# Message stage of the second graph layer: filter and message buffers moved into the gather ring's space, batched place loads and message stores on the GpSimd queue, and shared load semaphores

A Trainium2 kernel in raw Bass, reviewed for correctness before it was run.

## The reference

~~~python
import numpy as np
import jax
import jax.numpy as jnp
def _softmax(x, axis=-1):
    return jax.nn.softmax(x, axis=axis)
def _gelu(x):
    return jax.nn.gelu(x, approximate=True)
def _silu(x):
    return jax.nn.silu(x)
def _sigmoid(x):
    return jax.nn.sigmoid(x)
def _layernorm(x, axis=-1, eps=1e-05):
    m = jnp.mean(x, axis=axis, keepdims=True)
    v = jnp.var(x, axis=axis, keepdims=True)
    return (x - m) / jnp.sqrt(v + eps)
def _scatter_add(tgt, idx, src, axis=0):
    return tgt.at[idx].add(src)
def _segment_sum(src, seg, n):
    return jax.ops.segment_sum(src, seg, n)
kernel_name = 'mk_gnn_resnorm_d4_gnn_r8_ded740'
def setup_inputs(seed: int=0):
    np.random.seed(seed)
    _w = jnp.asarray
    def _rec_inputs():
        import jax
        import jax.numpy as jnp
        _gk = jax.random.key(seed)
        x = -0.0003713 + 1 * jax.random.normal(jax.random.fold_in(_gk, 1), (6250, 128), jnp.float32)
        src = jax.random.randint(jax.random.fold_in(_gk, 2), (100000,), 0, 6250, jnp.int32)
        dst = jax.random.randint(jax.random.fold_in(_gk, 3), (100000,), 0, 6250, jnp.int32)
        _o = jnp.argsort(dst, stable=True)
        src = src[_o]
        dst = dst[_o]
        edge_attr_128 = -8.16379e-05 + 0.999858 * jax.random.normal(jax.random.fold_in(_gk, 11), (100000, 128), jnp.float32)
        edge_attr_64 = -5.16925e-05 + 1.00005 * jax.random.normal(jax.random.fold_in(_gk, 12), (100000, 64), jnp.float32)
        return (x, src, dst, edge_attr_128, edge_attr_64)
    x, src, dst, edge_attr_128, edge_attr_64 = _rec_inputs()
    def _L0_gnn_setup():
        import jax, jax.numpy as jnp
        import numpy as np
        NEG_SLOPE = 0.2
        key = jax.random.key(seed)
        ks = jax.random.split(key, 10)
        N, E, D, ED = (12500, 200000, 128, 64)
        x = jax.random.normal(ks[0], (N, D), dtype=jnp.float32)
        edge_index = jax.random.randint(ks[1], (2, E), 0, N, dtype=jnp.int32)
        edge_attr = jax.random.normal(ks[2], (E, ED), dtype=jnp.float32)
        s = 1.0 / np.sqrt(D)
        W = jax.random.normal(ks[3], (D, D), dtype=jnp.float32) * s
        att_src = jax.random.normal(ks[4], (D,), dtype=jnp.float32) * s
        att_dst = jax.random.normal(ks[5], (D,), dtype=jnp.float32) * s
        bias = jnp.zeros((D,), dtype=jnp.float32)
        We = jax.random.normal(ks[6], (ED, D), dtype=jnp.float32) / np.sqrt(ED)
        be = jnp.zeros((D,), dtype=jnp.float32)
        return {'x': x, 'edge_index': edge_index, 'edge_attr': edge_attr, 'W': W, 'att_src': att_src, 'att_dst': att_dst, 'bias': bias, 'We': We, 'be': be}
    _L0_gnn_all = _L0_gnn_setup()
    _L0_gnn_in = {k: v for k, v in _L0_gnn_all.items() if k in ('W', 'att_src', 'att_dst', 'bias', 'We', 'be')}
    del _L0_gnn_all
    def _L1_gnn_setup():
        import jax, jax.numpy as jnp
        import numpy as np
        LOG2 = 0.6931471824645996
        def ssp(x):
            return jax.nn.softplus(x) - LOG2
        N, M, F = (6250, 100000, 128)
        key = jax.random.key(seed)
        ks = jax.random.split(key, 12)
        def glorot(k, shape):
            lim = np.sqrt(6.0 / (shape[0] + shape[1])).astype(np.float32)
            return jax.random.uniform(k, shape, jnp.float32, -lim, lim)
        return {'node': jax.random.normal(ks[0], (N, F), jnp.float32), 'edge': jax.random.normal(ks[1], (M, F), jnp.float32), 'edge_index': jax.random.randint(ks[2], (2, M), 0, N, jnp.int32), 'Wn': glorot(ks[3], (F, 128)), 'We1': glorot(ks[4], (F, 128)), 'be1': jnp.zeros((128,), jnp.float32), 'We2': glorot(ks[5], (128, 128)), 'be2': jnp.zeros((128,), jnp.float32), 'W2': glorot(ks[6], (128, 128)), 'b2': jnp.zeros((128,), jnp.float32), 'W3': glorot(ks[7], (128, 128)), 'b3': jnp.zeros((128,), jnp.float32)}
    _L1_gnn_all = _L1_gnn_setup()
    _L1_gnn_in = {k: v for k, v in _L1_gnn_all.items() if k in ('Wn', 'We1', 'be1', 'We2', 'be2', 'W2', 'b2', 'W3', 'b3')}
    del _L1_gnn_all
    def _L2_gnn_setup():
        import jax, jax.numpy as jnp
        import numpy as np
        N_NODES = 12500
        key = jax.random.key(seed)
        k1, k2, k3 = jax.random.split(key, 3)
        x = jax.random.normal(k1, (N_NODES, 128), dtype=jnp.float32)
        edge_index = jax.random.randint(k2, (2, 200000), 0, N_NODES, dtype=jnp.int64)
        W = jax.random.normal(k3, (128, 128), dtype=jnp.float32) * 0.05
        b = jnp.zeros((128,), dtype=jnp.float32)
        return {'x': x, 'edge_index': edge_index, 'W': W, 'b': b}
    _L2_gnn_all = _L2_gnn_setup()
    _L2_gnn_in = {k: v for k, v in _L2_gnn_all.items() if k in ('W', 'b')}
    del _L2_gnn_all
    def _L3_gnn_setup():
        import jax, jax.numpy as jnp
        import numpy as np
        N_NODES = 1250
        N_EDGES = 80000
        D_IN = 128
        D_HID = 128
        key = jax.random.key(seed)
        k_x, k_e, k_w1, k_w2 = jax.random.split(key, 4)
        x = jax.random.normal(k_x, (N_NODES, D_IN), dtype=jnp.float32)
        edge_index = jax.random.randint(k_e, (2, N_EDGES), 0, N_NODES, dtype=jnp.int32)
        s1 = 1.0 / np.sqrt(D_IN)
        s2 = 1.0 / np.sqrt(D_HID)
        W1 = jax.random.normal(k_w1, (D_IN, D_HID), dtype=jnp.float32) * s1
        b1 = jnp.zeros((D_HID,), dtype=jnp.float32)
        W2 = jax.random.normal(k_w2, (D_HID, D_HID), dtype=jnp.float32) * s2
        b2 = jnp.zeros((D_HID,), dtype=jnp.float32)
        return {'x': x, 'edge_index': edge_index, 'W1': W1, 'b1': b1, 'W2': W2, 'b2': b2}
    _L3_gnn_all = _L3_gnn_setup()
    _L3_gnn_in = {k: v for k, v in _L3_gnn_all.items() if k in ('W1', 'b1', 'W2', 'b2')}
    del _L3_gnn_all
    return {'x': x, 'src': src, 'dst': dst, 'edge_attr_128': edge_attr_128, 'edge_attr_64': edge_attr_64, 'L0_gnn_W': _L0_gnn_in['W'], 'L0_gnn_att_src': _L0_gnn_in['att_src'], 'L0_gnn_att_dst': _L0_gnn_in['att_dst'], 'L0_gnn_bias': _L0_gnn_in['bias'], 'L0_gnn_We': _L0_gnn_in['We'], 'L0_gnn_be': _L0_gnn_in['be'], 'L1_gnn_Wn': _L1_gnn_in['Wn'], 'L1_gnn_We1': _L1_gnn_in['We1'], 'L1_gnn_be1': _L1_gnn_in['be1'], 'L1_gnn_We2': _L1_gnn_in['We2'], 'L1_gnn_be2': _L1_gnn_in['be2'], 'L1_gnn_W2': _L1_gnn_in['W2'], 'L1_gnn_b2': _L1_gnn_in['b2'], 'L1_gnn_W3': _L1_gnn_in['W3'], 'L1_gnn_b3': _L1_gnn_in['b3'], 'L2_gnn_W': _L2_gnn_in['W'], 'L2_gnn_b': _L2_gnn_in['b'], 'L3_gnn_W1': _L3_gnn_in['W1'], 'L3_gnn_b1': _L3_gnn_in['b1'], 'L3_gnn_W2': _L3_gnn_in['W2'], 'L3_gnn_b2': _L3_gnn_in['b2']}
def reference(x, src, dst, edge_attr_128, edge_attr_64, L0_gnn_W, L0_gnn_att_src, L0_gnn_att_dst, L0_gnn_bias, L0_gnn_We, L0_gnn_be, L1_gnn_Wn, L1_gnn_We1, L1_gnn_be1, L1_gnn_We2, L1_gnn_be2, L1_gnn_W2, L1_gnn_b2, L1_gnn_W3, L1_gnn_b3, L2_gnn_W, L2_gnn_b, L3_gnn_W1, L3_gnn_b1, L3_gnn_W2, L3_gnn_b2):
    import jax
    import jax.numpy as jnp
    def _L0_gnn_ref(x, edge_index, edge_attr, W, att_src, att_dst, bias, We, be):
        import jax, jax.numpy as jnp
        import numpy as np
        NEG_SLOPE = 0.2
        N = x.shape[0]
        edge_feat = edge_attr @ We + be
        h = x @ W
        loop = jnp.arange(N, dtype=edge_index.dtype)
        src = jnp.concatenate([edge_index[0], loop])
        dst = jnp.concatenate([edge_index[1], loop])
        a_s = h @ att_src
        a_d = h @ att_dst
        e = jax.nn.leaky_relu(a_s[src] + a_d[dst], NEG_SLOPE)
        seg_max = jax.ops.segment_max(e, dst, num_segments=N)
        e = jnp.exp(e - seg_max[dst])
        denom = jax.ops.segment_sum(e, dst, num_segments=N)
        alpha = e / (denom[dst] + 1e-16)
        out = jax.ops.segment_sum(h[src] * alpha[:, None], dst, num_segments=N)
        return out + bias
    def _L1_gnn_ref(node, edge, edge_index, Wn, We1, be1, We2, be2, W2, b2, W3, b3):
        import jax, jax.numpy as jnp
        import numpy as np
        LOG2 = 0.6931471824645996
        def ssp(x):
            return jax.nn.softplus(x) - LOG2
        N = node.shape[0]
        xn = node @ Wn
        f = ssp(edge @ We1 + be1)
        f = f @ We2 + be2
        msg = xn[edge_index[1]] * f
        agg = jax.ops.segment_sum(msg, edge_index[0], num_segments=N)
        h = ssp(agg @ W2 + b2)
        h = h @ W3 + b3
        return node + h
    def _L2_gnn_ref(x, edge_index, W, b):
        import jax, jax.numpy as jnp
        import numpy as np
        N_NODES = 12500
        N = x.shape[0]
        h = x @ W.T
        loops = jnp.arange(N, dtype=edge_index.dtype)
        src = jnp.concatenate([edge_index[0], loops])
        dst = jnp.concatenate([edge_index[1], loops])
        deg = jax.ops.segment_sum(jnp.ones_like(dst, dtype=h.dtype), dst, num_segments=N)
        dinv = jnp.where(deg > 0, jax.lax.rsqrt(deg), 0.0)
        norm = dinv[src] * dinv[dst]
        msgs = h[src] * norm[:, None]
        out = jax.ops.segment_sum(msgs, dst, num_segments=N)
        return out + b
    def _L3_gnn_ref(x, edge_index, W1, b1, W2, b2):
        import jax, jax.numpy as jnp
        import numpy as np
        N_NODES = 1250
        N_EDGES = 80000
        D_IN = 128
        D_HID = 128
        src = edge_index[0]
        dst = edge_index[1]
        msgs = x[src]
        agg = jax.ops.segment_sum(msgs, dst, num_segments=x.shape[0])
        h = agg + x
        h = jax.nn.relu(h @ W1 + b1)
        out = h @ W2 + b2
        return out
    edge_index = jnp.stack([src, dst])
    x = _layernorm(x + _L0_gnn_ref(x, edge_index, edge_attr_64, L0_gnn_W, L0_gnn_att_src, L0_gnn_att_dst, L0_gnn_bias, L0_gnn_We, L0_gnn_be), axis=-1)
    x = _layernorm(x + _L1_gnn_ref(x, edge_attr_128, edge_index, L1_gnn_Wn, L1_gnn_We1, L1_gnn_be1, L1_gnn_We2, L1_gnn_be2, L1_gnn_W2, L1_gnn_b2, L1_gnn_W3, L1_gnn_b3), axis=-1)
    x = _layernorm(x + _L2_gnn_ref(x, edge_index, L2_gnn_W, L2_gnn_b), axis=-1)
    x = _layernorm(x + _L3_gnn_ref(x, edge_index, L3_gnn_W1, L3_gnn_b1, L3_gnn_W2, L3_gnn_b2), axis=-1)
    return x
_drawn_inputs = setup_inputs
def setup_inputs(seed=0):
    import zlib
    import numpy as np
    out = dict(_drawn_inputs(seed))
    spreads = {'L0_gnn_bias': (0.0, 0.1),
     'L0_gnn_be': (0.0, 0.1),
     'L1_gnn_be1': (0.0, 0.1),
     'L1_gnn_be2': (0.0, 0.1),
     'L1_gnn_b2': (0.0, 0.1),
     'L1_gnn_b3': (0.0, 0.1),
     'L2_gnn_b': (0.0, 0.1),
     'L3_gnn_b1': (0.0, 0.417),
     'L3_gnn_b2': (0.0, 0.321)}
    factors = {}
    for name, (base, spread) in spreads.items():
        noise = np.random.default_rng([zlib.crc32(name.encode()), seed]).standard_normal(out[name].shape)
        drawn = base * np.exp(spread * noise) if base else spread * noise
        out[name] = jnp.asarray(drawn.astype(out[name].dtype))
    for name, factor in factors.items():
        out[name] = (out[name] * factor).astype(out[name].dtype)
    return out
~~~

## The kernel before

This version passed the check below.

Parts that the change does not touch are left out, as marked.

~~~python
from contextlib import ExitStack
import concourse.bass as bass
from concourse import mybir
F32, BF16, I32, U32 = mybir.dt.float32, mybir.dt.bfloat16, mybir.dt.int32, mybir.dt.uint32
ALU = mybir.AluOpType
ACT = mybir.ActivationFunctionType
AX = mybir.AxisListType
P = 128
N, E, D = 6250, 100000, 128
NB = -(-N // P)
LAST = N - (NB - 1) * P
FULL = (NB - 1) * P
GRP = 4
STEPS = -(-(E // P + 1 + NB - 1) // GRP) * GRP
TICKS = STEPS // GRP
SG = -(-STEPS // P)
SW = SG * P
EW = STEPS * P
LOGN = 17
PLACES = 1 << LOGN
SF = PLACES // P
LOGF = SF.bit_length() - 1
LP = -(-E // SF)
LREST = E - (LP - 1) * SF
NO_NODE = 7000
SRC_BITS, EID_BITS = 13, 17
KEY_BASE = 0x40000000
KEY_MASK = KEY_BASE - 1
PAD_KEY = 0x7F000000
SIGN = 0x80000000
BIG = float(2 ** 100)
LOG2 = 0.6931471824645996
SLOPE = 0.2
EPS = 1e-5
RT = 10
RING = RT * GRP
SPAN = 16 * GRP
ARENA_WORDS = 29900
BAD_SRC = 8000
FT = 3
CHUNKS = -(-E // P)
FTICKS = -(-CHUNKS // GRP)
EC = FTICKS * GRP * P
HR = 6
SETS = [list(range(b, min(b + GRP, NB))) for b in range(0, NB, GRP)]
NS = len(SETS)
TRIOS = [list(range(b, min(b + 3, NB))) for b in range(0, NB, 3)]
class Count:
    def __init__(self, sem):
        self.sem, self.n = sem, 0
    def __call__(self, ins):
        ins.then_inc(self.sem, 1)
        self.n += 1
        return self.n
def sort_plan():
    plan = []
    for k in range(1, LOGN + 1):
        plan.append(("flip", k))
# ... lines 59 to 62 left out
        for d in distances:
# ... lines 64 to 66 left out
            plan.append(("pair", abs(d)))
    return plan
PLAN = sort_plan()
def span(n):
    return SETS[n][0], SETS[n][-1] + 1
def width(n):
    return len(SETS[n]) * P
def run(generator):
    for _ in generator:
        pass
def weave(pieces, background, turns):
# ... lines 78 to 80 left out
    while live or any(left):
        live = [g for g in live if next(g, "end") != "end"]
        turn += 1
        for k, gen in enumerate(background):
            if left[k] and (turn % 3 == 1 or not live):
                left[k] -= 1
                next(gen, None)
def background_turns(t):
    return (1, 1 + (t % 5 == 0))
def build_program(nc, A, out):
    with ExitStack() as ctx:
        def sb(name, shape, dt=F32):
            return ctx.enter_context(nc.sbuf_tensor(name, shape, dt))
        def dram(name, shape, dt=F32):
            return nc.dram_tensor(name, shape, dt, kind="Internal").ap()
        def sem(name):
            return ctx.enter_context(nc.semaphore(name))
# ... lines 98 to 111 left out
        bank = [ctx.enter_context(nc.psum_tensor(f"bank{i}", [P, 512], F32)) for i in range(8)]
# ... lines 113 to 132 left out
        MATS = ("L0_gnn_W", "L1_gnn_Wn", "L1_gnn_We1", "L1_gnn_We2", "L1_gnn_W2", "L1_gnn_W3",
                "L2_gnn_W", "L3_gnn_W1", "L3_gnn_W2")
        ROWS = ("L0_gnn_att_src", "L0_gnn_att_dst", "L0_gnn_bias", "L1_gnn_be2", "L1_gnn_b3",
                "L2_gnn_b", "L3_gnn_b2")
        COLS = ("L1_gnn_be1", "L1_gnn_b2", "L3_gnn_b1")
# ... lines 138 to 140 left out
        WEIGHTS_IN = 16 * (len(MATS) + len(ROWS) + len(COLS))
# ... lines 142 to 211 left out
        local_row = [part([P, GRP * P], BF16) for _ in range(3)]
        edge_t = [*xt, part([P, GRP * P])]
        magn = [part([P, GRP * P]) for _ in range(2)]
        plus = [part([P, GRP * P]) for _ in range(2)]
        filters = [part([P, GRP, D]) for _ in range(2)]
        before_ring = taken[0]
        gathered = part([P, RING, D + 2])
        hot = [part([P, GRP, P]) for _ in range(2)]
        order_row, order_col, order_index, order_src = (
            gathered[:, 0, 0:P], gathered[:, 1, 0:P], gathered[0:1, 2, 0:P].bitcast(I32), gathered[0:1, 3, 0:P].bitcast(I32))
        taken[0] = 0
        res = [part([P, GRP, D]) for _ in range(4)]
        xb = [part([P, GRP, D]) for _ in range(2)]
        degree_part = part([P, SW])
        deg_t = part([P, SG, P])
        hot_copy = part([P, P], BF16)
        group_hot = part([P, SG, NB])
        xn = part([P, NB + 1, D])
        filter_in = [part([P, GRP, D]) for _ in range(FT)]
        local_in = [part([P, GRP * P], BF16) for _ in range(FT)]
        hot_n = [part([P, GRP * P]) for _ in range(2)]
        message = [part([P, GRP, D]) for _ in range(FT)]
        third_buf = [part([P, GRP * P]) for _ in range(2)]
        nmagn = [part([P, GRP * P]) for _ in range(2)]
        nplus = [part([P, GRP * P]) for _ in range(2)]
        assert taken[0] <= before_ring, (taken[0], before_ring)
        iotas = sem("iotas")
        cleared = sem("cleared")
        constants = sem("constants")
        ahead_loaded, index_loaded = sem("ahead_loaded"), sem("index_loaded")
        x_loaded, weights_loaded = sem("x_loaded"), sem("weights_loaded")
        order_made, order_moved, order_soft, row_ready, row_turned, col_made, src_in = (
            sem("order_" + n) for n in ("made", "moved", "soft", "row_ready", "row_turned", "col_made", "src_in"))
        start_out, start_in, local_made, local_out = (
            sem(n) for n in ("start_out", "start_in", "local_made", "local_out"))
        descents_made, descents_summed, keys_made = sem("descents_made"), sem("descents_summed"), sem("keys_made")
        off_bias_made, gat_w_made = sem("off_bias_made"), sem("gat_w_made")
        below_cleared = sem("below_cleared")
        counted = sem("counted")
        table_turned, table_kept, table_done, table_put = (sem("table_" + n) for n in ("turned", "kept", "done", "put"))
        gat_table_out = sem("gat_table_out")
        sort_step = [sem(f"sort_step{k}") for k in range(2)]
        sort_turned = [sem(f"sort_turned{k}") for k in range(2)]
        sort_kept = [sem(f"sort_kept{k}") for k in range(2)]
        list_sorted = sem("list_sorted")
        list_out = sem("list_out")
        offsets_summed = sem("offsets_summed")
        blocks_made = sem("blocks_made")
        starts_made = sem("starts_made")
        blk_out = sem("blk_out")
        blk_in = sem("blk_in")
        windows_in = sem("windows_in")
        win_made = sem("win_made")
        win_turned = sem("win_turned")
        win_taken = sem("win_taken")
        selfs_made, selfs_turned, selfs_kept, selfs_spread, gat_ready = (
            sem(n) for n in ("selfs_made", "selfs_turned", "selfs_kept", "selfs_spread", "gat_ready"))
        ring = [sem(f"ring{k}") for k in range(RT)]
        edge_in = [sem(f"edge_in{k}") for k in range(3)]
        f_hidden, f_log, f_plus, f_done, f_made = (
            sem("filter_" + n) for n in ("hidden", "log", "plus", "done", "made"))
        f_out = [sem(f"filter_out{k}") for k in range(2)]
        fold_made, f_zero = sem("fold_made"), sem("filter_zero")
        f_in = [sem(f"filter_in{k}") for k in range(FT)]
        m_hot, m_spread, m_made = (sem("message_" + n) for n in ("hot", "spread", "made"))
        m_out = [sem(f"message_out{k}") for k in range(FT)]
        (hot_made, hot_turned, masked, max_taken, dst_put, parts_split, drop_made, paired, pair_taken,
         edge_made, weight_made, scale_made, hot_weighted, product_done, summed) = (
            sem("gat_" + n) for n in ("hot_made", "hot_turned", "masked", "max_taken", "dst_put", "parts_split",
                                      "drop_made", "paired", "pair_taken", "edge_made", "weight_made",
                                      "scale_made", "hot_weighted", "product_done", "summed"))
        vec = sem("vector_own")
        degree_added, degree_zeroed, degree_turned, degree_kept, degree_summed, degree_rooted = (
            sem("degree_" + n) for n in ("added", "zeroed", "turned", "kept", "summed", "rooted"))
        local_row_in = [sem(f"local_row_in{k}") for k in range(3)]
        fold_done, fold_taken, gcn_w_turned, gcn_w_kept = (
            sem(n) for n in ("fold_done", "fold_taken", "gcn_w_turned", "gcn_w_kept"))
        acc_zeroed = sem("acc_zeroed")
        n1_res, n1_mean, n1_std, n1_x, n1_turned, n1_kept, n1_done, n1_rows = (
            sem("n1_" + n) for n in ("res", "mean", "std", "x", "turned", "kept", "done", "rows"))
        (n2_turned, n2_kept, n2_first, n2_log, n2_plus, n2_second, n2_res, n2_mean, n2_rstd, n2_x, n2_xturned,
         n2_xkept, n2_third, n2_rows) = (
            sem("n2_" + n) for n in ("turned", "kept", "first", "log", "plus", "second", "res", "mean", "rstd",
                                     "x", "xturned", "xkept", "third", "rows"))
        table_out = [sem(f"table{k}_out") for k in (1, 2)]
        plain_hot, plain_product, plain_summed = sem("plain_hot"), sem("plain_product"), sem("plain_summed")
        n3_mean, n3_std, n3_x, n3_acc = (sem("n3_" + n) for n in ("mean", "std", "x", "acc"))
        n4_turned, n4_kept, n4_first, n4_relu, n4_second, n4_res, n4_mean, n4_std, n4_x = (
            sem("n4_" + n) for n in ("turned", "kept", "first", "relu", "second", "res", "mean", "std", "x"))
        out_written = sem("out_written")
        IOTAS, CONSTANTS = 5, 6
        LAYERS = {"gat": 0, "cf": 1, "gcn": 2, "gin": 3}
        laps = [len(range(k, TICKS, RT)) for k in range(RT)]
        def slot(t, s=0):
            return (t % RT) * GRP + s
        def ring_value(layer, t):
            return 16 * GRP * (LAYERS[layer] * laps[t % RT] + t // RT + 1)
        def sum_place(t, s):
            return bank[4 + t % 2 + 2 * (s // 3)][:, (s % 3) * (D + 2):(s % 3) * (D + 2) + D + 1]
        def pair_place(t):
            return bank[6 + (t + 1) % 2][:, 2 * P:2 * P + 6 * GRP]
        def steps_before(at):
            return sum(2 if kind == "flip" else kind == "pair" for kind, _ in PLAN[:at])
        def vector(e):
            own = Count(vec)
            own_unsorted = Count(sem("vector_unsorted"))
            def after(n):
                e.wait_ge(vec, n)
            def make_keys(hi, lo, lo_bits, own):
                t = own(e.memset(keys[0][:, :].bitcast(I32), PAD_KEY))
                k0 = keys[0][0:LP, :]
                e.wait_ge(index_loaded, 64)
                e.wait_ge(own.sem, t)
                t = own(e.tensor_scalar(k0, hi[:, :], lo_bits, KEY_BASE, ALU.logical_shift_left, ALU.bitwise_or))
                e.wait_ge(own.sem, t)
                return own(e.tensor_tensor(k0, k0, lo, ALU.bitwise_or))
            def sort_keys(i):
                cur, n, turns, turned = 0, 0, 0, False
                step = sort_step[i]
                for kind, k in PLAN:
                    if kind == "flip":
                        base = place if k == 1 else place_x
                        if n:
                            e.wait_ge(step, n)
# ... lines 336 to 343 left out
                    elif kind == "turn":
                        turns, turned, cur = turns + 1, True, 1 - cur
                        yield
                    else:
                        a = keys[cur][:, :].bitcast(F32).rearrange("p (n two m) -> p n two m", two=2, m=k)
                        b = keys[1 - cur][:, :].bitcast(F32).rearrange("p (n two m) -> p n two m", two=2, m=k)
                        if turned:
                            e.wait_ge(sort_kept[i], 2 * turns)
                        else:
                            e.wait_ge(step, n)
                        turned = False
# ... lines 355 to 437 left out
            e.wait_ge(iotas, IOTAS)
            e.tensor_scalar(ident[:, :], iota_free[:, :], iota_part[:, 0:1], None, ALU.is_equal).then_inc(constants, 1)
            e.wait_ge(constants, 1)
            e.tensor_copy(ident_bf[:, :], ident[:, :]).then_inc(constants, 1)
            e.tensor_scalar(big_ident[:, :], ident[:, :], BIG, None, ALU.mult).then_inc(constants, 1)
            e.memset(neg_big_row[:, :], -BIG).then_inc(constants, 1)
            e.memset(ones_row[:, :], 1.0).then_inc(constants, 1)
            e.memset(ones[:, :], 1.0).then_inc(constants, 1)
            e.memset(half_base[:, :], 0.0)
            e.memset(zero_row[:, :], 0.0)
            e.tensor_scalar(off_bias[:, :], off_bias[:, :], 0.5, None, ALU.add).then_inc(off_bias_made, 1)
            clear_below(0)
            own(e.memset(zeros[:, :], 0.0))
# ... lines 451 to 474 left out
            for name in ("L1_gnn_be1", "L1_gnn_b2"):
                own(e.tensor_scalar(neg_col[name][:, :], cols[name][:, :], -1.0, None, ALU.mult))
                e.tensor_scalar(fold_col[name][:, :], cols[name][:, :], -LOG2, None, ALU.add).then_inc(fold_made, 1)
            own(e.memset(acc[:, NB, :], 0.0))
            own(e.memset(acc[:, 0:NB, D:D + 1], 1.0))
# ... lines 480 to 517 left out
            with e.If_ne(flag, 0):
# ... lines 519 to 521 left out
                run(sort_keys(0))
                e.wait_ge(sort_step[0], steps_before(len(PLAN)))
                e.memset(flip[:, :].bitcast(I32), 0).then_inc(order_made, 1)
                q = own_unsorted(e.tensor_scalar(keys[1][:, :], keys[0][:, :], (1 << EID_BITS) - 1, None,
                                                 ALU.bitwise_and))
                e.wait_ge(own_unsorted.sem, q)
                e.tensor_scalar(keys[1][:, :], keys[1][:, :], float(E - 1), None, ALU.min).then_inc(order_made, 1)
                with e.Fori(0, CHUNKS) as _:
                    e.wait_ge(f_log, 1)
# ... lines 531 to 547 left out
            run(step_table(0, SRC_BITS, NB * P))
            e.wait_ge(table_put, len(TRIOS))
            e.wait_ge(win_taken, 4)
            e.tensor_copy(self_tmp[:, NB:NB + 1], zeros[:, 0:1])
# ... lines 552 to 555 left out
            e.tensor_scalar(block_hot[:, :], blk_row[0][0:NB + 1, :], iota_part[0:NB + 1, 0:1], None,
                            ALU.is_equal).then_inc(selfs_made, 1)
            e.wait_ge(selfs_turned, 1)
            e.tensor_copy(part_t[:, :, :], bank[0][0:NB + 1, 0:2 * P].rearrange("p (a n) -> p a n", a=2)
# ... lines 560 to 579 left out
            def gat_hot(t):
# ... lines 581 to 583 left out
                e.tensor_tensor(hot_bf[t % HR][:, :, :], iota_free[:, :].unsqueeze(1).to_broadcast([P, GRP, P]),
                                local[0][:, i:i + GRP].unsqueeze(2).to_broadcast([P, GRP, P]),
                                ALU.is_equal).then_inc(hot_made, 1)
                yield
            def gat_turn(t):
                e.wait_ge(local_row_in[t % 3], 16 * (t // 3 + 1))
                if t >= 3:
                    e.wait_ge(paired, t - 2)
# ... lines 592 to 658 left out
            def gat_sum(t):
# ... lines 660 to 662 left out
                for s in range(GRP):
                    i = t * GRP + s
                    if s == 3:
                        e.wait_ge(paired, min(t + 4, TICKS))
                    if i:
                        e.wait_ge(summed, i)
# ... lines 669 to 679 left out
            def second_list():
# ... lines 681 to 695 left out
                after(t)
                e.wait_ge(local_out, 16)
                yield
                yield from sort_keys(1)
                e.wait_ge(sort_step[1], steps_before(len(PLAN)))
                e.tensor_copy(descents[:, :], descents[:, :]).then_inc(list_sorted, 1)
                yield
# ... lines 703 to 715 left out
            def gat_over():
                e.wait_ge(summed, STEPS)
                e.wait_ge(win_taken, 8)
                for k in range(2):
                    e.wait_ge(f_out[k], 16 * FTICKS // 2)
            def stats_of(n, mean):
                for k, b in enumerate(SETS[n]):
# ... lines 723 to 737 left out
            for t in range(NS + 3):
# ... lines 739 to 742 left out
                if n < NS:
                    b0, b1 = span(n)
                    q = own(e.tensor_tensor(xb[n % 2][:, 0:b1 - b0, :], x_sb[:, b0:b1, :],
                                            rows["L0_gnn_bias"][:, :].unsqueeze(1).to_broadcast([P, b1 - b0, D]),
                                            ALU.add))
                    after(q)
# ... lines 749 to 765 left out
                    yield
            def plain_layer(which, base):
                for t in range(TICKS + 4):
                    if 0 <= t - 3 < TICKS:
                        run(plain_sum(which, t - 3, plain_product, plain_summed, base))
                    n = t - 1
                    if 0 <= n < TICKS:
                        i = n * GRP
                        if base // GRP + n > 1:
                            e.wait_ge(plain_product, base // GRP + n - 1)
                        e.tensor_tensor(hot[n % 2][:, :, :], iota_free[:, :].unsqueeze(1).to_broadcast([P, GRP, P]),
                                        local[which][:, i:i + GRP].unsqueeze(2).to_broadcast([P, GRP, P]),
                                        ALU.is_equal).then_inc(plain_hot, 1)
                e.wait_ge(plain_summed, base + STEPS)
            e.memset(degree_part[:, STEPS:SW], 0.0).then_inc(degree_zeroed, 1)
            for t in range(TICKS + 2):
                n = t
                if n < TICKS:
                    e.wait_ge(f_in[n % FT], 16 * (GRP + 1) * (n // FT + 1))
                    if n > 1:
                        e.wait_ge(m_spread, n - 1)
                        e.wait_ge(degree_added, (n - 1) * GRP)
                    e.tensor_scalar(hot_n[n % 2][:, :], local_in[n % FT][:, :], iota_part[:, 0:1], None,
                                    ALU.is_equal).then_inc(m_hot, 1)
                n = t - 2
                if n >= 0:
                    e.wait_ge(m_spread, n + 1)
                    if n >= FT:
                        e.wait_ge(m_out[n % FT], 16 * (n // FT))
                    e.tensor_tensor(message[n % FT][:, :, :], bank[n % 2][:, :].rearrange("p (s d) -> p s d", s=GRP),
                                    filter_in[n % FT][:, :, :], ALU.mult).then_inc(m_made, 1)
            own(e.tensor_tensor(group_hot[:, :, :], blk_col[0][:, :].unsqueeze(2).to_broadcast([P, SG, NB]),
                                iota_free[:, 0:NB].unsqueeze(1).to_broadcast([P, SG, NB]), ALU.is_equal))
            e.wait_ge(degree_turned, 1)
            e.tensor_copy(deg_t[:, 0:4, :], bank[0][:, :].rearrange("p (g n) -> p g n", n=P))
            e.tensor_copy(deg_t[:, 4:SG, :], bank[1][:, 0:(SG - 4) * P].rearrange("p (g n) -> p g n", n=P)
                          ).then_inc(degree_kept, 1)
            e.wait_ge(acc_zeroed, NS + 1)
            plain_layer(1, 0)
            for t in range(NS + 12):
                n = t - 11
                if 0 <= n < NS:
                    b0, b1 = span(n)
                    if n == 0:
                        e.wait_ge(degree_rooted, 1)
                    e.wait_ge(n2_third, n + 1)
                    e.wait_ge(n2_turned, n + 1)
                    e.tensor_tensor(acc[:, b0:b1, 0:D],
                                    bank[6 + n % 2][:, 0:width(n)].rearrange("p (b d) -> p b d", d=D),
                                    inv_sqrt_deg[:, b0:b1].unsqueeze(2).to_broadcast([P, b1 - b0, D]),
                                    ALU.mult).then_inc(n2_rows, 1)
                n = t - 7
# ... lines 818 to 877 left out
        def scalar(e):
# ... lines 879 to 902 left out
            def put_in_order():
# ... lines 904 to 910 left out
                with e.Fori(0, CHUNKS * P, P) as c:
                    e.dma_start(order_index.bitcast(U32), flat_order[:, bass.ds(c, P)]).then_inc(order_moved, 16)
                    e.wait_ge(order_moved, 16)
                    e.sem_clear(order_moved)
                    for q in range(P // 32):
                        e.load(regs, order_index[:, 32 * q:32 * q + 32])
                        for k in range(32):
                            r, at = e.snap(regs[k], min_val=0, max_val=E - 1), 32 * q + k
                            e.dma_start(order_row[at:at + 1, :], rows_of[bass.ds(r, 1), :]).then_inc(order_moved, 16)
                            e.dma_start(order_src[:, at:at + 1], src_of[bass.ds(r, 1), :]).then_inc(order_moved, 16)
                    e.wait_ge(order_moved, 32 * P)
                    e.sem_clear(order_moved)
# ... lines 923 to 936 left out
                    e.sem_clear(f_made)
                    e.dma_start(filter_table[bass.ds(c + EW, P), :], filters[0][:, 0, :]).then_inc(order_moved, 16)
                    e.dma_start(flat_src[:, bass.ds(c, P)], order_src).then_inc(order_moved, 16)
                    e.wait_ge(order_moved, 32)
                    e.sem_clear(order_moved)
# ... lines 942 to 968 left out
            e.dma_start(local_rows.rearrange("(g p s) -> p g s", p=P, s=P),
                        local_steps.rearrange("p (g s) -> p g s", s=P)).then_inc(local_out, 16)
            def gat_dst(t):
                i, c = t * GRP, t * GRP % SPAN
# ... lines 973 to 1047 left out
            for n in range(TICKS):
                e.wait_ge(m_hot, n + 1)
                for s in range(GRP):
                    i = n * GRP + s
# ... lines 1052 to 1098 left out
        def tensor(e):
            def sort_keys(i):
                cur, n = 0, 0
                for at, (kind, k) in enumerate(PLAN):
                    if kind == "flip":
                        yield
                    elif kind == "turn":
                        for h in range(2):
                            if h:
                                e.wait_ge(sort_kept[i], n)
                            else:
                                e.wait_ge(sort_step[i], steps_before(at))
                            for q in range(4 * h, 4 * h + 4):
                                ins = e.transpose(bank[3][:, (q % 4) * P:(q % 4 + 1) * P],
# ... lines 1113 to 1197 left out
            e.wait_ge(gat_ready, 1)
            e.wait_ge(table_put, len(TRIOS))
            def gat_mask(t):
                e.wait_ge(hot_made, t + 1)
# ... lines 1202 to 1225 left out
            def gat_product(t):
                e.wait_ge(hot_weighted, t + 1)
                e.wait_ge(pair_taken, min(t + 2, TICKS))
                if t > 1:
                    e.wait_ge(summed, (t - 1) * GRP)
# ... lines 1231 to 1244 left out
            def f_hidden_of(u):
                e.wait_ge(edge_in[u % 3], 16 * (u // 3 + 1))
                if u:
                    e.wait_ge(f_plus, u)
# ... lines 1249 to 1267 left out
            def turn(n, bk, src, kept, lag, turned):
# ... lines 1269 to 1272 left out
                ins.then_inc(turned, 1)
            def times(n, bk, buf, mat, done, bias_row=None):
                cnt = len(SETS[n])
                if bias_row is not None:
# ... lines 1277 to 1296 left out
            for n in range(TICKS):
                if n % 4 == 0:
                    e.load(blocks, blk_int[0][:, n * GRP:n * GRP + 16])
                e.wait_ge(m_hot, n + 1)
                if n > 1:
                    e.wait_ge(m_made, n - 1)
                for s in range(GRP):
                    b = e.snap(blocks[(n * GRP + s) % 16], min_val=0, max_val=NB)
# ... lines 1305 to 1318 left out
            e.wait_ge(degree_zeroed, 1)
            e.wait_ge(m_made, TICKS)
            for g in range(SG):
                ins = e.transpose(bank[g // 4][:, (g % 4) * P:(g % 4 + 1) * P], degree_part[:, g * P:(g + 1) * P],
# ... lines 1323 to 1378 left out
        def gpsimd(e):
            def gather(dst, table, index, done):
                e.indirect_dma_start(out=dst, out_offset=None, in_=table,
                                     in_offset=bass.IndirectOffsetOnAxis(ap=index, axis=0)).then_inc(done, 16)
            def windows(i):
                e.wait_ge(starts_made, (1, 3)[i])
# ... lines 1385 to 1389 left out
            e.iota(iota_free[:, :], [[1, P]], base=0, channel_multiplier=0, **loose).then_inc(iotas, 1)
            e.iota(iota_part[:, :], [[0, 1]], base=0, channel_multiplier=1, **loose).then_inc(iotas, 1)
            e.iota(off_bias[:, :], [[-P, NB + 1]], base=0, channel_multiplier=0, **loose).then_inc(iotas, 1)
            e.iota(step_no[:, :], [[P, SG]], base=0, channel_multiplier=1, **loose).then_inc(iotas, 1)
# ... lines 1394 to 1408 left out
            background = [iter(()), second_list()]
            for t in range(TICKS):
                weave([], background, background_turns(t))
                if t >= RT:
                    e.wait_ge(product_done, t - RT + 1)
                for s in range(GRP):
                    i = t * GRP + s
                    gather(gathered[:, slot(t, s), :], gat_table, pick[0][:, i:i + 1], ring[t % RT])
            for g in background:
                run(g)
            for n in range(NS):
                b0, b1 = span(n)
                e.wait_ge(n1_res, n + 1)
                e.memset(acc[:, b0:b1, 0:D], 0.0).then_inc(acc_zeroed, 1)
            e.memset(xn[:, NB, :], 0.0).then_inc(acc_zeroed, 1)
            def plain_layer(table, which, base):
                for t in range(TICKS):
                    if t >= RT:
                        e.wait_ge(plain_product, base + t - RT + 1)
                    for s in range(GRP):
                        i = t * GRP + s
                        gather(gathered[:, slot(t, s), 0:D], table, pick[which][:, i:i + 1], ring[t % RT])
            for k in range(FT):
                e.wait_ge(m_out[k], 16 * len(range(k, TICKS, FT)))
            plain_layer(message_table, 1, 0)
            e.wait_ge(plain_summed, STEPS)
            e.wait_ge(table_out[0], 16 * NS)
            plain_layer(node_table[0], 0, TICKS)
            e.wait_ge(plain_summed, 2 * STEPS)
            e.wait_ge(table_out[1], 16 * NS)
            plain_layer(node_table[1], 0, 2 * TICKS)
        def sync(e):
            for k, name in enumerate(("dst", "src")):
                tile, flat = list_index[name][:, :].bitcast(I32), A[name]
                e.wait_ge(cleared, k + 1)
                e.dma_start(tile[0:LP - 1, :], flat[0:(LP - 1) * SF].rearrange("(p f) -> p f", f=SF)
                            ).then_inc(index_loaded, 16)
                e.dma_start(tile[LP - 1:LP, 0:LREST], flat[(LP - 1) * SF:E].rearrange("(p f) -> p f", p=1)
                            ).then_inc(index_loaded, 16)
            e.wait_ge(cleared, 4)
            e.dma_start(ahead[0:LP - 1, :].bitcast(I32), A["dst"][1:(LP - 1) * SF + 1].rearrange("(p f) -> p f", f=SF)
                        ).then_inc(ahead_loaded, 16)
# ... lines 1451 to 1457 left out
            for name in ROWS:
                e.dma_start(rows[name][:, :], A[name].rearrange("(o d) -> o d", o=1).to_broadcast([P, D])
                            ).then_inc(weights_loaded, 16)
            for name in COLS:
                e.dma_start(cols[name][:, :], A[name].rearrange("(d o) -> d o", o=1)).then_inc(weights_loaded, 16)
            e.wait_ge(table_put, len(TRIOS))
            e.dma_start(gat_table.rearrange("(b p) d -> p b d", p=P), acc[:, 0:NB, :]).then_inc(gat_table_out, 16)
            e.wait_ge(list_sorted, 1)
            e.dma_start(sorted_keys[0].rearrange("(p f) -> p f", p=P), keys[0][:, :]).then_inc(list_out, 16)
            e.wait_ge(gat_ready, 1)
            flat_local = local_rows.rearrange("(o s) -> o s", o=1)
            def edges_in(u):
                if u > 2:
                    e.wait_ge(f_hidden, u - 2)
                e.dma_start(edge_t[u % 3][:, :], A["edge_cols"][:, u * GRP * P:(u + 1) * GRP * P]
                            ).then_inc(edge_in[u % 3], 16)
            def places_in(t):
                if t >= 3:
                    e.wait_ge(hot_turned, t - 2)
                e.dma_start(local_row[t % 3][:, :],
                            flat_local[:, t * GRP * P:(t + 1) * GRP * P].to_broadcast([P, GRP * P])
                            ).then_inc(local_row_in[t % 3], 16)
            def filters_out(u):
                e.wait_ge(f_made, u + 1)
                e.dma_start(filter_table[u * GRP * P:(u + 1) * GRP * P, :].rearrange("(s p) d -> p s d", p=P),
                            filters[u % 2][:, :, :]).then_inc(f_out[u % 2], 16)
            def second_list():
# ... lines 1485 to 1497 left out
                e.wait_ge(blk_out, 2 * 16)
                e.dma_start(blk_row[1][:, :], step_block[1].rearrange("(o s) -> o s", o=1).to_broadcast([P, SW])
                            ).then_inc(blk_in, 16)
            for k in range(2):
                at = k * EW + (CHUNKS * P if k else EC)
                n = ((k + 1) * EW - at) // P
                e.dma_start(filter_table[at:(k + 1) * EW, :].rearrange("(s p) d -> p s d", p=P),
                            zero_row[:, :].unsqueeze(1).to_broadcast([P, n, D])).then_inc(f_zero, 16)
            e.wait_ge(start_in, 16)
            e.wait_ge(local_out, 16)
            background = [iter(()), second_list()]
            for t in range(TICKS + 6):
                weave([], background, background_turns(t))
                if t < TICKS:
                    places_in(t)
                if t < FTICKS:
                    edges_in(t)
                if 0 <= t - 6 < FTICKS:
                    filters_out(t - 6)
            for g in background:
                run(g)
            for k in range(2):
                e.wait_ge(f_out[k], 16 * FTICKS // 2)
            e.wait_ge(f_zero, 32)
            e.wait_ge(local_out, 16)
            e.wait_ge(summed, STEPS)
            e.wait_ge(win_taken, 8)
            starts = [e.register(f"start_reg{k}").__enter__() for k in range(16)]
            messages = message_table.rearrange("(p f) d -> p f d", p=P)
            for t in range(TICKS + 3):
                n = t
                if n < TICKS:
                    if n >= FT:
                        e.wait_ge(m_made, n - FT + 1)
                    e.dma_start(local_in[n % FT][:, :],
                                flat_local[:, n * GRP * P:(n + 1) * GRP * P].to_broadcast([P, GRP * P])
                                ).then_inc(f_in[n % FT], 16)
                    if n % 4 == 0:
                        e.load(starts, start_row[:, n * GRP:n * GRP + 16])
                    for s in range(GRP):
                        at = e.snap(starts[(n * GRP + s) % 16], min_val=0, max_val=2 * EW - P)
                        e.dma_start(filter_in[n % FT][:, s, :], filter_table[bass.ds(at, P), :]
                                    ).then_inc(f_in[n % FT], 16)
                n = t - 3
                if n >= 0:
                    e.wait_ge(m_made, n + 1)
                    e.dma_start(messages[:, n * GRP:(n + 1) * GRP, :], message[n % FT][:, :, :]
                                ).then_inc(m_out[n % FT], 16)
            for n in range(NS):
                b0, b1 = span(n)
                e.wait_ge(n2_rows, n + 1)
                e.dma_start(node_table[0][b0 * P:b1 * P, :].rearrange("(b p) d -> p b d", p=P), acc[:, b0:b1, 0:D]
                            ).then_inc(table_out[0], 16)
            for n in range(NS):
                b0, b1 = span(n)
                e.wait_ge(n3_x, n + 1)
                e.dma_start(node_table[1][b0 * P:b1 * P, :].rearrange("(b p) d -> p b d", p=P), x_sb[:, b0:b1, :]
                            ).then_inc(table_out[1], 16)
            for n in range(NS):
                b0, b1 = span(n)
                e.wait_ge(n4_x, n + 1)
                if b1 < NB:
                    e.dma_start(out[b0 * P:b1 * P, :].rearrange("(b p) d -> p b d", p=P), x_sb[:, b0:b1, :]
                                ).then_inc(out_written, 16)
                else:
                    e.dma_start(out[b0 * P:N, :], x_sb[0:LAST, b0, :]).then_inc(out_written, 16)
            e.wait_ge(out_written, 16 * NS)
# ... lines 1565 to 1570 left out
INPUTS = ["x", "src", "dst", "edge_attr_128", "L0_gnn_W", "L0_gnn_att_src", "L0_gnn_att_dst", "L0_gnn_bias",
          "L1_gnn_Wn", "L1_gnn_We1", "L1_gnn_be1", "L1_gnn_We2", "L1_gnn_be2", "L1_gnn_W2", "L1_gnn_b2",
          "L1_gnn_W3", "L1_gnn_b3", "L2_gnn_W", "L2_gnn_b", "L3_gnn_W1", "L3_gnn_b1", "L3_gnn_W2", "L3_gnn_b2"]
def kernel(**inputs):
# ... lines 1575 to 1581 left out
    for name in INPUTS + ["edge_cols"]:
        arrays[name] = edge_cols if name == "edge_cols" else np.ascontiguousarray(inputs[name])
        args[name] = nc.dram_tensor(name, arrays[name].shape, mybir.dt.from_np(arrays[name].dtype),
                                    kind="ExternalInput").ap()
    out = nc.dram_tensor("out", (N, D), F32, kind="ExternalOutput").ap()
    build_program(nc, args, out)
    return run(nc, [arrays], core_ids=[0]).results[0]["out"]
~~~

## The change

The change deepens the pipeline that builds the edge messages of the second layer. Filters get six slots and messages four, laid over the gather ring, which is idle between the attention layer and the first plain layer. Place rows are loaded four ticks at a time into two buffers. Those loads and the message stores move from the sync queue to GpSimd, so that sync does nothing but stream filters. The filter loads reuse the six semaphores of the attention layer's edge and place loads, which keeps the number of semaphores unchanged.

~~~diff
--- before.py
+++ after.py
@@ -36,9 +36,11 @@
 RING = RT * GRP
 SPAN = 16 * GRP
 ARENA_WORDS = 29900
 BAD_SRC = 8000
-FT = 3
+FT = 6
+MT = 4
+LT = 4
 CHUNKS = -(-E // P)
 FTICKS = -(-CHUNKS // GRP)
 EC = FTICKS * GRP * P
 HR = 6
@@ -226,16 +228,18 @@
         deg_t = part([P, SG, P])
         hot_copy = part([P, P], BF16)
         group_hot = part([P, SG, NB])
         xn = part([P, NB + 1, D])
-        filter_in = [part([P, GRP, D]) for _ in range(FT)]
-        local_in = [part([P, GRP * P], BF16) for _ in range(FT)]
+        local_in = [part([P, LT * GRP * P], BF16) for _ in range(2)]
         hot_n = [part([P, GRP * P]) for _ in range(2)]
-        message = [part([P, GRP, D]) for _ in range(FT)]
         third_buf = [part([P, GRP * P]) for _ in range(2)]
         nmagn = [part([P, GRP * P]) for _ in range(2)]
         nplus = [part([P, GRP * P]) for _ in range(2)]
         assert taken[0] <= before_ring, (taken[0], before_ring)
+        taken[0] = before_ring
+        filter_in = [part([P, GRP, D]) for _ in range(FT)]
+        message = [part([P, GRP, D]) for _ in range(MT)]
+        assert taken[0] <= before_ring + RING * (D + 2), taken[0]
         iotas = sem("iotas")
         cleared = sem("cleared")
         constants = sem("constants")
         ahead_loaded, index_loaded = sem("ahead_loaded"), sem("index_loaded")
@@ -266,25 +270,25 @@
         win_taken = sem("win_taken")
         selfs_made, selfs_turned, selfs_kept, selfs_spread, gat_ready = (
             sem(n) for n in ("selfs_made", "selfs_turned", "selfs_kept", "selfs_spread", "gat_ready"))
         ring = [sem(f"ring{k}") for k in range(RT)]
-        edge_in = [sem(f"edge_in{k}") for k in range(3)]
+        sync_in = [sem(f"sync_in{k}") for k in range(6)]
+        edge_in, local_row_in, f_in = sync_in[0:3], sync_in[3:6], sync_in
         f_hidden, f_log, f_plus, f_done, f_made = (
             sem("filter_" + n) for n in ("hidden", "log", "plus", "done", "made"))
         f_out = [sem(f"filter_out{k}") for k in range(2)]
         fold_made, f_zero = sem("fold_made"), sem("filter_zero")
-        f_in = [sem(f"filter_in{k}") for k in range(FT)]
+        l_in = [sem(f"places_in{k}") for k in range(2)]
         m_hot, m_spread, m_made = (sem("message_" + n) for n in ("hot", "spread", "made"))
-        m_out = [sem(f"message_out{k}") for k in range(FT)]
+        m_out = [sem(f"message_out{k}") for k in range(MT)]
         (hot_made, hot_turned, masked, max_taken, dst_put, parts_split, drop_made, paired, pair_taken,
          edge_made, weight_made, scale_made, hot_weighted, product_done, summed) = (
             sem("gat_" + n) for n in ("hot_made", "hot_turned", "masked", "max_taken", "dst_put", "parts_split",
                                       "drop_made", "paired", "pair_taken", "edge_made", "weight_made",
                                       "scale_made", "hot_weighted", "product_done", "summed"))
         vec = sem("vector_own")
         degree_added, degree_zeroed, degree_turned, degree_kept, degree_summed, degree_rooted = (
             sem("degree_" + n) for n in ("added", "zeroed", "turned", "kept", "summed", "rooted"))
-        local_row_in = [sem(f"local_row_in{k}") for k in range(3)]
         fold_done, fold_taken, gcn_w_turned, gcn_w_kept = (
             sem(n) for n in ("fold_done", "fold_taken", "gcn_w_turned", "gcn_w_kept"))
         acc_zeroed = sem("acc_zeroed")
         n1_res, n1_mean, n1_std, n1_x, n1_turned, n1_kept, n1_done, n1_rows = (
@@ -305,8 +309,11 @@
         def slot(t, s=0):
             return (t % RT) * GRP + s
         def ring_value(layer, t):
             return 16 * GRP * (LAYERS[layer] * laps[t % RT] + t // RT + 1)
+        def f_value(n):
+            k = n % FT
+            return 16 * (len(range(k % 3, FTICKS if k < 3 else TICKS, 3)) + GRP * (n // FT + 1))
         def sum_place(t, s):
             return bank[4 + t % 2 + 2 * (s // 3)][:, (s % 3) * (D + 2):(s % 3) * (D + 2) + D + 1]
         def pair_place(t):
             return bank[6 + (t + 1) % 2][:, 2 * P:2 * P + 6 * GRP]
@@ -780,20 +787,23 @@
             e.memset(degree_part[:, STEPS:SW], 0.0).then_inc(degree_zeroed, 1)
             for t in range(TICKS + 2):
                 n = t
                 if n < TICKS:
-                    e.wait_ge(f_in[n % FT], 16 * (GRP + 1) * (n // FT + 1))
+                    if n % LT == 0:
+                        e.wait_ge(l_in[n // LT % 2], 16 * (n // LT // 2 + 1))
                     if n > 1:
                         e.wait_ge(m_spread, n - 1)
                         e.wait_ge(degree_added, (n - 1) * GRP)
-                    e.tensor_scalar(hot_n[n % 2][:, :], local_in[n % FT][:, :], iota_part[:, 0:1], None,
-                                    ALU.is_equal).then_inc(m_hot, 1)
+                    places = local_in[n // LT % 2][:, n % LT * GRP * P:(n % LT + 1) * GRP * P]
+                    e.tensor_scalar(hot_n[n % 2][:, :], places, iota_part[:, 0:1], None, ALU.is_equal
+                                    ).then_inc(m_hot, 1)
                 n = t - 2
                 if n >= 0:
                     e.wait_ge(m_spread, n + 1)
-                    if n >= FT:
-                        e.wait_ge(m_out[n % FT], 16 * (n // FT))
-                    e.tensor_tensor(message[n % FT][:, :, :], bank[n % 2][:, :].rearrange("p (s d) -> p s d", s=GRP),
+                    e.wait_ge(f_in[n % FT], f_value(n))
+                    if n >= MT:
+                        e.wait_ge(m_out[n % MT], 16 * (n // MT))
+                    e.tensor_tensor(message[n % MT][:, :, :], bank[n % 2][:, :].rearrange("p (s d) -> p s d", s=GRP),
                                     filter_in[n % FT][:, :, :], ALU.mult).then_inc(m_made, 1)
             own(e.tensor_tensor(group_hot[:, :, :], blk_col[0][:, :].unsqueeze(2).to_broadcast([P, SG, NB]),
                                 iota_free[:, 0:NB].unsqueeze(1).to_broadcast([P, SG, NB]), ALU.is_equal))
             e.wait_ge(degree_turned, 1)
@@ -1427,10 +1437,29 @@
                         e.wait_ge(plain_product, base + t - RT + 1)
                     for s in range(GRP):
                         i = t * GRP + s
                         gather(gathered[:, slot(t, s), 0:D], table, pick[which][:, i:i + 1], ring[t % RT])
-            for k in range(FT):
-                e.wait_ge(m_out[k], 16 * len(range(k, TICKS, FT)))
+            e.wait_ge(local_out, 16)
+            flat_local = local_rows.rearrange("(o s) -> o s", o=1)
+            messages = message_table.rearrange("(p f) d -> p f d", p=P)
+            def places_in(b):
+                if b > 1:
+                    e.wait_ge(m_hot, (b - 1) * LT)
+                e.dma_start(local_in[b % 2][:, :],
+                            flat_local[:, b * LT * GRP * P:(b + 1) * LT * GRP * P].to_broadcast([P, LT * GRP * P])
+                            ).then_inc(l_in[b % 2], 16)
+            places_in(0)
+            places_in(1)
+            for t in range(TICKS + 2):
+                if t % LT == 2 and 1 < t // LT + 1 < TICKS // LT:
+                    places_in(t // LT + 1)
+                n = t - 2
+                if n >= 0:
+                    e.wait_ge(m_made, n + 1)
+                    e.dma_start(messages[:, n * GRP:(n + 1) * GRP, :], message[n % MT][:, :, :]
+                                ).then_inc(m_out[n % MT], 16)
+            for k in range(MT):
+                e.wait_ge(m_out[k], 16 * len(range(k, TICKS, MT)))
             plain_layer(message_table, 1, 0)
             e.wait_ge(plain_summed, STEPS)
             e.wait_ge(table_out[0], 16 * NS)
             plain_layer(node_table[0], 0, TICKS)
@@ -1522,28 +1551,17 @@
             e.wait_ge(local_out, 16)
             e.wait_ge(summed, STEPS)
             e.wait_ge(win_taken, 8)
             starts = [e.register(f"start_reg{k}").__enter__() for k in range(16)]
-            messages = message_table.rearrange("(p f) d -> p f d", p=P)
-            for t in range(TICKS + 3):
-                n = t
-                if n < TICKS:
-                    if n >= FT:
-                        e.wait_ge(m_made, n - FT + 1)
-                    e.dma_start(local_in[n % FT][:, :],
-                                flat_local[:, n * GRP * P:(n + 1) * GRP * P].to_broadcast([P, GRP * P])
+            for n in range(TICKS):
+                if n >= FT:
+                    e.wait_ge(m_made, n - FT + 1)
+                if n % 4 == 0:
+                    e.load(starts, start_row[:, n * GRP:n * GRP + 16])
+                for s in range(GRP):
+                    at = e.snap(starts[(n * GRP + s) % 16], min_val=0, max_val=2 * EW - P)
+                    e.dma_start(filter_in[n % FT][:, s, :], filter_table[bass.ds(at, P), :]
                                 ).then_inc(f_in[n % FT], 16)
-                    if n % 4 == 0:
-                        e.load(starts, start_row[:, n * GRP:n * GRP + 16])
-                    for s in range(GRP):
-                        at = e.snap(starts[(n * GRP + s) % 16], min_val=0, max_val=2 * EW - P)
-                        e.dma_start(filter_in[n % FT][:, s, :], filter_table[bass.ds(at, P), :]
-                                    ).then_inc(f_in[n % FT], 16)
-                n = t - 3
-                if n >= 0:
-                    e.wait_ge(m_made, n + 1)
-                    e.dma_start(messages[:, n * GRP:(n + 1) * GRP, :], message[n % FT][:, :, :]
-                                ).then_inc(m_out[n % FT], 16)
             for n in range(NS):
                 b0, b1 = span(n)
                 e.wait_ge(n2_rows, n + 1)
                 e.dma_start(node_table[0][b0 * P:b1 * P, :].rearrange("(b p) d -> p b d", p=P), acc[:, b0:b1, 0:D]
~~~

## The check

The check is the build for the chip, then a run in the instruction-level simulator with its race detector on. The run must end, and the outputs must be finite and agree with the reference within bounds. The ways it can end:

A. it passes
B. a data race: two accesses to the same memory (SBUF, PSUM or DRAM) that nothing orders, a PSUM bank conflict among them
C. a semaphore race: a wait that different increments can meet, or an increment or clear that is not ordered with a wait and can change what the wait sees
D. deadlock or hang: instructions wait on each other for ever, whether the build finds the cycle, the simulator stops, or the run times out
E. NaN or inf turns up in an output or on the way
F. wrong values: finite, but they differ from the reference by more than the check allows
G. a read of memory that was never written or still holds another tile's data, or an access out of bounds
H. the build refuses the kernel: no space, an operand or instruction that the hardware rules do not allow, or a check of the builder such as low-precision accumulation
I. the chip stops the program with an error

## The review, before the run

Constants: NB=49, STEPS=832, TICKS=208, FTICKS=196, RING=40, FT=6, MT=4, LT=4, so there are 52 place blocks.

**Overlay on the gather ring (least trusted).** `filter_in` takes 6·512=3072 words and `message` takes 4·512=2048. The 5120 words fit in the ring's 40·130=5200, so the new assert holds and `hot` is not touched.
- On entry, sync writes `filter_in` only after `e.wait_ge(summed, STEPS)`. Every attention product has then been read out of PSUM, so every gather has landed and been consumed. Vector writes `message` later in its own program.
- On exit, GpSimd waits `m_made` up to TICKS and then all `m_out`, before `plain_layer(message_table, 1, 0)` gathers into the ring. The first wait covers vector's reads of `filter_in`. The second covers the store reads of `message` and the DRAM writes the gathers depend on.

**Lower arena.** The second layout shrinks. `local_in` now starts where `filter_in` did, and every word used was already overwritten in the old second layout. GpSimd reaches `places_in(0)` after `n1_res` for all NS sets, which vector raises after `gat_over`. That function waits `summed`, `win_taken` and `f_out`, so the attention tiles are dead.

**Shared semaphores.**
- `sync_in[0:3]` carry edge loads: 66, 65 and 65 increments of 16. `sync_in[3:6]` carry place rows: 70, 69 and 69. `f_value` uses `len(range(k % 3, FTICKS if k < 3 else TICKS, 3))`, which gives exactly these numbers, plus GRP loads per turn.
- The largest value is 16·(70+4·35)=3360.
- The old tensor waits on `edge_in` lead through `f_made` to `filters_out`, which sync passes first. The old vector waits on `local_row_in` precede `summed`. No filter increment can meet an earlier wait.
- Only sync increments these six. Only GpSimd increments `l_in` and `m_out`. The count is 12 before and after.

**Filter slots.** Sync waits `m_made` ≥ n−5 before refilling the slot of n−6. Vector waited `f_in` before that multiply, so one turn per semaphore is in flight. The `f_in` wait moved from the one-hot to the multiply, which is the only visible reader.

**Place blocks.** Block b waits `m_hot` ≥ 4(b−1), so all four one-hots of block b−2 are done. Calls at t=6,10,…,202 give b=2…51. With the two initial calls, all 52 blocks load once. Vector waits 16·(n//4//2+1) on the first tick of each block, and later ticks follow in program order. The slice stays within 2048 columns, and the last block ends at 106496 of 114688 in `local_rows`. GpSimd waits `local_out` itself.

**Message slots.** Vector waits `m_out[n % MT]` ≥ 16·(n//4), so message n−4 has left. GpSimd stores n after `m_made` ≥ n+1, so two stores never overlap on one semaphore. The final counts are 52 each.

**Cycle check.** Vector needs block 2 at one-hot 8. GpSimd issues it at t=6, after needing `m_made` ≥ 4, which vector gives in its trip 5. Multiplies 4 and 5 need stores 0 and 1, issued at t=2 and 3. Sync needs progress six ticks back. No cycle exists, and later trips repeat this spacing.

**Other checks.** PSUM banks 0 and 1 and `hot_n` keep their `m_made`, `m_spread` and `degree_added` waits. The broadcast place load and the message store are plain same-dtype copies, which GpSimd may issue. The Trainium skill's DMA page bars PSUM operands and unordered dependent copies, and neither occurs here. All four filter columns are written before use. The arithmetic is unchanged.

**Residual doubt.** Omitted lines might use `message`, `filter_in` or `gathered` outside these phases. Nothing shown suggests that for `message` or `filter_in`.

A 86%, B 5%, C 3%, D 2%, E 0.5%, F 1%, G 1%, H 1%, I 0.5%.

Forecast: A

## The result

The version passed the check. It also gave the right result on a Trainium2 chip.

## Which parts matter

Each of these was run through the same check:

- the change without its part at lines 788 to 795 (from `e.tensor_scalar(hot_n[n % 2][:, :], local_in[n % FT][:, :], iota_part[`) of the kernel before: was refused by the build ("AssertionError: tensor_scalar free size mismatch: AP[0] has 512 elements per partition, AP[1] has 2048 elements per partition /   line 1603, in kernel: build_program(nc, args, out) /   line 1582, in build_program: block.vector(vector)")
- the change without its part at lines 1431 to 1545 (from `for k in range(FT):`) of the kernel before: was refused by the build ("IndexError: list index out of range /   line 1597, in kernel: build_program(nc, args, out) /   line 1579, in build_program: block.gpsimd(gpsimd)")

## Why

The version passed the build and the simulator with its race detector, and it gave the right result on a Trainium2 chip. No run removed a single wait, so the account of which line carries which order comes from reading the code. Apart from the two runs with a part left out, no slip named below was run.

**Filters and messages over the gather ring.** Six filters and four messages take 10·512 = 5120 words, and the ring holds 40·130 = 5200, so `assert taken[0] <= before_ring + RING * (D + 2), taken[0]` holds and `hot` is not reached.
- On the way in, sync writes `filter_in` only after `e.wait_ge(summed, STEPS)`, when the attention layer has consumed every gather.
- On the way out, GpSimd passes `e.wait_ge(m_made, n + 1)` for every n and then `e.wait_ge(m_out[k], 16 * len(range(k, TICKS, MT)))`. Only then does `plain_layer(message_table, 1, 0)` gather into the same bytes.
- Without the final `m_out` loop, the gathers of the first ten ticks, which wait for no product, could have read `message_table` rows not yet landed.

**Shared load semaphores.** `f_value` starts from the loads of the attention phase: 66, 65 and 65 for the edge semaphores, and 70, 69 and 69 for the place semaphores. It then adds four loads per turn.
- The choice `FTICKS if k < 3 else TICKS` matters exactly. With `FTICKS` for all six, the last three bases would be 66, 65 and 65. Each is four too low, which is one whole turn.
- The first wait on each of those semaphores would then have been met by attention loads alone, before any filter had landed.
- The old waiters are finished when filter loads begin. Sync has passed every `f_made` and `summed`, so no filter increment can meet an earlier wait.

**Filter slots.** Sync refills a slot after `e.wait_ge(m_made, n - FT + 1)`, which is the multiply that last read it. Vector waits `e.wait_ge(f_in[n % FT], f_value(n))` before that multiply. Only one turn of four loads is therefore in flight per semaphore.

**Place blocks.** The two first calls and the calls at t = 6, 10, …, 202 load blocks 0 to 51, once each. Block b waits for `(b - 1) * LT` one-hots, so the buffer of block b−2 is finished. Vector waits on the first tick of a block, and program order covers the other three. One run bears on the indexing: without the part at lines 788 to 795 the build stopped at "AP[0] has 512 elements per partition, AP[1] has 2048 elements per partition". The sliced `places` operand is needed with the wide buffers.

**Message slots.** Vector waits for the store four ticks earlier, and GpSimd issues store n only after multiply n. Two stores on one `m_out` semaphore cannot overlap. The second run left out the part at lines 1431 to 1545 and ended in "list index out of range" in the GpSimd block. This agrees with the old loop over `range(FT)`, now six, indexing four `m_out` semaphores.

**No cycle.** Vector's one-hot 8 needs place block 2. GpSimd issues that at t = 6, after stores 0 to 3, which need `m_made` of 4. Vector reaches 4 in its trip 5. Multiply 4, in trip 6, needs store 0, which GpSimd issues at t = 2.

**Not settled.** Both runs with a part left out stopped in the build, so they show that the parts belong together and say nothing of order. GpSimd's safe entry into the low arena rests on `n1_res` following `gat_over`, whose call stands in lines left out. No timing is shown, so the gain from the deeper pipeline is open.

## On a chip

The Trainium skill's DMA page states that two transfers in flight on one semaphore can meet a wait before the first has fully landed. Here the waits read from the code keep one turn per semaphore in flight, and the reported chip result was right. Nothing shown says how many chip runs stand behind that result.

## The review in hindsight

The forecast was right. The deciding steps were the overlay check in both directions and the arithmetic for the shared semaphores: "`f_value` uses `len(range(k % 3, FTICKS if k < 3 else TICKS, 3))`, which gives exactly these numbers, plus GRP loads per turn." That step counted the old increments per semaphore instead of accepting the reuse as sound.

The cycle check also held because it placed `places_in` before the store within the GpSimd trip and counted what each engine had produced by then.

One statement is thinner than it reads. The review says `n1_res` is raised "after `gat_over`" as a plain fact, though the call that fixes that order is not printed. The passing run agrees with it, and the residual doubt named only other uses of the buffers, not this link.

## What to carry to other kernels

When a semaphore is reused for a second phase, count the first phase's increments on each one separately: a base that is one turn's worth of loads too low would let the first wait through early. When a buffer is laid over another, look for the order at both ends, including the last reads by outgoing stores before the old owner writes again. When a depth constant is split into several, check every loop and index that used it; in the run with that part left out, a leftover loop over the old name was refused by the build because the old name's new value exceeded the list's length, and a smaller value would not have raised that error.
